# Cross-attention with layer norms, feed-forward block and a chunked recurrence

A Trainium2 kernel in raw Bass, and a series of changes to it. Each change is traced through the code, then its result is given.

Each phase is one block in which the engines run their own programs and only semaphores order them. In `normalize_and_project` the sync engine loads row blocks into the single buffer `x_in`, loads weights into the two slots of `w_raw`, and stores results from rings of four slots. The Vector engine takes the statistics, normalizes into `x_norm` and splits weights into high and low F32R parts and takes the low parts of activations and column outputs, while GpSimd computes `rstd` and ScalarE rounds the high parts of activations and copies results out. TensorE turns `x_norm`, multiplies each beta vector into the bank `beta_ps`, and sums three high/low products per `kc` into one of four `acc` banks. The loops peel the first and last trips and run the middle ones with a register index, so waits are written as counts in the block number.

## The inputs

The reference program's inputs, by name, type and shape:

~~~text
x: float32 [2, 1024, 512]
ctx_1024: float32 [2, 2048, 512]
itok_BxS2_4_31999: int32 [2, 2048]
ctxb_2048x64: float32 [2, 2048, 64]
L0_xattn_Wq: float32 [512, 512]
L0_xattn_Wkv: float32 [1024, 512]
L0_xattn_Wo: float32 [512, 512]
L0_xattn_bo: float32 [512]
L0_xattn_ln_q_g: float32 [512]
L0_xattn_ln_q_b: float32 [512]
L0_xattn_ln_kv_g: float32 [512]
L0_xattn_ln_kv_b: float32 [512]
L0_xattn_W1: float32 [2048, 512]
L0_xattn_b1: float32 [2048]
L0_xattn_W2: float32 [512, 2048]
L0_xattn_b2: float32 [512]
L1_xattn_A: float32 [64, 64]
L1_xattn_Bmat: float32 [512, 64]
L1_xattn_Cmat: float32 [64, 512]
L1_xattn_W_in: float32 [512, 512]
L1_xattn_b_in: float32 [512]
L1_xattn_W_qkv: float32 [1536, 512]
L1_xattn_b_qkv: float32 [1536]
L1_xattn_W_o: float32 [512, 512]
L1_xattn_b_o: float32 [512]
L1_xattn_W_prog: float32 [512, 64]
L1_xattn_b_prog: float32 [512]
L1_xattn_g1: float32 [512]
L1_xattn_beta1: float32 [512]
L1_xattn_g2: float32 [512]
L1_xattn_beta2: float32 [512]
~~~

## The kernel

This version passes the check below. Parts that the changes do not touch are left out, as marked.

~~~python
import concourse.bass as bass
from concourse import mybir
from contextlib import ExitStack
F32 = mybir.dt.float32
F32R = mybir.dt.float32r
ALU = mybir.AluOpType
ACT = mybir.ActivationFunctionType
AX = mybir.AxisListType
P = 128
B, NQ, NK, D = 2, 1024, 2048, 512
KC = D // P
DFF = 4 * D
FC = DFF // P
H0, HD0 = 16, 32
H1, HD1 = 8, 64
S = 64
PP = 64
TB = 512
RT = TB // P
QB = NQ // TB
KB = NK // TB
KT = NK // P
EPS = 1e-5
VECTORS = [("ln_q_g", KC), ("ln_q_b", KC), ("ln_kv_g", KC), ("ln_kv_b", KC), ("bo", KC), ("b1", FC), ("b2", KC),
           ("g1", KC), ("beta1", KC), ("g2", KC), ("beta2", KC), ("b_in", KC), ("bq", KC), ("bk", KC), ("bv", KC),
           ("b_o", KC), ("b_prog", KC)]
COL = {}
for _name, _n in VECTORS:
    COL[_name] = (sum(n for _, n in COL.values()), _n)
NCOLS = sum(n for _, n in VECTORS)
class Ctx:
    last = None
    def __init__(self, nc, phase):
        self.nc, self.phase, self.stack = nc, phase, ExitStack()
        self.sems, self.sem_stack = [], ExitStack()
    def __enter__(self):
        self.before = Ctx.last
        return self
    def __exit__(self, *a):
        if self.before:
            self.before[1].close()
        Ctx.last = (self.sems, self.sem_stack)
        return self.stack.__exit__(*a)
    def sb(self, name, shape, dt=F32):
        return self.stack.enter_context(self.nc.sbuf_tensor(f"{self.phase}_{name}", shape, dt))
    def bank(self, name, n=1):
        return self.stack.enter_context(self.nc.psum_tensor(f"{self.phase}_{name}", [P, n * TB], F32))
    def sem(self, name):
        self.sems.append(self.sem_stack.enter_context(self.nc.semaphore(f"{self.phase}_{name}")))
        return self.sems[-1]
    def clear_last(self, pool):
        if self.before:
            for sem in self.before[0]:
                pool.sem_clear(sem)
def wait(eng, sem, value):
    if not isinstance(value, int) or value > 0:
        eng.wait_ge(sem, value)
def wait_apart(eng, sem, value, passed):
    wait(eng, sem, value)
    if not isinstance(value, int):
        eng.sem_inc(passed, 1)
def each(eng, n, body):
    body(0)
    if n > 2:
        with eng.Fori(1, n - 1) as i:
            body(i)
    if n > 1:
        body(n - 1)
def is_last(i, n):
    return isinstance(i, int) and i == n - 1
def split3(pairs_a, pairs_b):
    return [(pairs_a[0], pairs_b[0]), (pairs_a[0], pairs_b[1]), (pairs_a[1], pairs_b[0])]
class Kept:
    def __init__(self, nc, stack):
        def sb(name, shape, dt=F32):
            return stack.enter_context(nc.sbuf_tensor(f"kept_{name}", shape, dt))
# ... lines 77 to 85 left out
    def col(self, name, j, n=1):
        first = COL[name][0] + j
        return self.cols[:, first:first + n]
    def bias_of(self, weight, j, n=1):
        first = weight.biascol + j
        return self.bias[:, first:first + n]
# ... lines 92 to 101 left out
            def _(sp):
                sp.dma_start(K.cols[:, :], A["cols"]).then_inc(loaded, 16)
                sp.dma_start(wprog[:, :], A["wprogT"]).then_inc(loaded, 16)
                sp.dma_start(probs[:, :, :], A["probsT"].rearrange("b p n -> p b n")).then_inc(probs_loaded, 16)
# ... lines 106 to 117 left out
            def _(pe):
                pe.wait_ge(loaded, 32)
                pe.wait_ge(summed, B)
                for m in range(KC):
                    pe.matmul(mod_ps[:, m * B:(m + 1) * B], wprog[:, m * P:(m + 1) * P], total[:, :],
                              start=True, stop=True).then_inc(multiplied, 1)
# ... lines 124 to 133 left out
    def __init__(self, name, src, gain, beta, extra, biascol):
        self.name, self.src, self.gain, self.beta, self.extra, self.biascol = name, src, gain, beta, extra, biascol
def normalize_and_project(nc, phase, K, rows, nblocks, row_weights, col_weights):
    weights = [w for w, *_ in row_weights] + [w for w, *_ in col_weights]
    NW = len(weights)
    groups = [("rows", n, rt) for n in range(len(row_weights)) for rt in range(RT)]
    groups += [("cols", n, m) for n in range(len(col_weights)) for m in range(KC)]
    NG, NR, NM = len(groups), len(row_weights) * RT, len(col_weights) * KC
    TURN_AT = max(NR, NG // 2)
    RING = 4
    def each_block(eng, body):
        def two(pair):
            for half in range(2):
                body(2 * pair + half, half)
        each(eng, nblocks // 2, two)
    with Ctx(nc, phase) as c:
        w_raw = c.sb("w_raw", [P, 2, KC, D])
        w_hi = [c.sb(f"{w.name}_hi", [P, KC, D], F32R) for w in weights]
        w_lo = [c.sb(f"{w.name}_lo", [P, KC, D], F32R) for w in weights]
        x_in = c.sb("x_in", [P, RT, D])
        x_norm = c.sb("x_norm", [P, RT, D])
        xt_hi = c.sb("xt_hi", [P, 2, KC, TB], F32R)
        xt_lo = c.sb("xt_lo", [P, 2, KC, TB], F32R)
        stats = c.sb("stats", [P, RT, 6])
        mv = c.sb("mv", [P, RT, 2])
        var_eps = c.sb("var_eps", [P, RT])
        rstd = c.sb("rstd", [P, RT])
        out_rows = c.sb("out_rows", [P, RING, D])
        out_hi = c.sb("out_hi", [P, RING, TB], F32R)
        out_lo = c.sb("out_lo", [P, RING, TB], F32R)
        turned = [c.bank(f"turned{i}") for i in range(2)]
        acc = [c.bank(f"acc{i}") for i in range(RING)]
        beta_ps = c.bank("beta_ps")
        w_rounded, w_split, beta_done, bias_kept = (
            c.sem(x) for x in ("w_rounded", "w_split", "beta_done", "bias_kept"))
        w_loaded = [c.sem(f"w_loaded{i}") for i in range(2)]
        x_loaded, stats_done, aggregated, eps_done, rstd_done, norm_done = (
            c.sem(x) for x in ("x_loaded", "stats_done", "aggregated", "eps_done", "rstd_done", "norm_done"))
        turned_done, hi_done, lo_done = (c.sem(x) for x in ("turned_done", "hi_done", "lo_done"))
        acc_done = c.sem("acc_done")
        passed = c.sem("passed")
        rows_ready, hi_ready, lo_ready = c.sem("rows_ready"), c.sem("hi_ready"), c.sem("lo_ready")
        rows_stored = [c.sem(f"rows_stored{i}") for i in range(RING)]
        cols_stored = [c.sem(f"cols_stored{i}") for i in range(RING)]
        with nc.Block() as block:
            @block.sync
            def _(sp):
                sp.dma_start(x_in[:, :, :], rows[0, :, :, :]).then_inc(x_loaded, 16)
                for n, w in enumerate(weights):
                    if n >= 2:
                        sp.wait_ge(w_split, n - 1)
                        sp.wait_ge(beta_done, n - 1)
                    sp.dma_start(w_raw[:, n % 2], w.src).then_inc(w_loaded[n % 2], 16)
                    if n == min(1, NW - 1):
                        sp.wait_ge(norm_done, RT)
                        sp.dma_start(x_in[:, :, :], rows[1, :, :, :]).then_inc(x_loaded, 16)
                def body(i, half):
                    for r in range(NR):
                        _, n, rt = groups[r]
                        sp.wait_ge(rows_ready, NR * i + r + 1)
                        sp.dma_start(row_weights[n][1][i, :, rt, :], out_rows[:, r % RING, :]).then_inc(rows_stored[r % RING], 16)
                    if not isinstance(i, int) or i + 2 < nblocks:
                        sp.wait_ge(norm_done, RT * (i + 1) + RT)
                        sp.dma_start(x_in[:, :, :], rows[i + 2, :, :, :]).then_inc(x_loaded, 16)
                    for k in range(NM):
                        _, n, m = groups[NR + k]
                        sp.wait_ge(lo_ready, NM * i + k + 1)
                        sp.dma_start(col_weights[n][1][:, m, i, :], out_hi[:, k % RING, :].bitcast(F32)).then_inc(cols_stored[k % RING], 16)
                        sp.dma_start(col_weights[n][2][:, m, i, :], out_lo[:, k % RING, :].bitcast(F32)).then_inc(cols_stored[k % RING], 16)
                each_block(sp, body)
                for slot in range(RING):
                    if NR:
                        sp.wait_ge(rows_stored[slot], 16 * (NR // RING) * nblocks)
                    sp.wait_ge(cols_stored[slot], 32 * (NM // RING) * nblocks)
            @block.gpsimd
            def _(pool):
                c.clear_last(pool)
                def body(i):
                    wait(pool, norm_done, RT * i)
                    wait_apart(pool, aggregated, RT * i + RT, passed)
                    pool.tensor_scalar(var_eps[:, :], mv[:, :, 1], EPS, None, ALU.add).then_inc(eps_done, 1)
                    pool.wait_ge(eps_done, i + 1)
                    pool.tensor_tensor(rstd[:, :], var_eps[:, :], K.halfpow[:, :], ALU.pow).then_inc(rstd_done, 1)
                each(pool, nblocks, body)
            @block.vector
            def _(dve):
                def split_weight(n, w):
                    dve.wait_ge(w_loaded[n % 2], 16 * (n // 2) + 16)
                    for kc in range(KC):
                        gain = K.col(w.gain, kc)
                        dve.tensor_scalar(w_hi[n][:, kc, :], w_raw[:, n % 2, kc, :], gain, None,
                                          ALU.mult).then_inc(w_rounded, 1)
                    for kc in range(KC):
                        gain = K.col(w.gain, kc)
                        dve.wait_ge(w_rounded, KC * n + kc + 1)
                        ins = dve.scalar_tensor_tensor(out=w_lo[n][:, kc, :], in0=w_raw[:, n % 2, kc, :], scalar=gain,
                                                       in1=w_hi[n][:, kc, :].bitcast(F32), op0=ALU.mult, op1=ALU.subtract)
                    ins.then_inc(w_split, 1)
                def keep_bias(n, w):
                    dve.wait_ge(beta_done, NW)
                    kept = K.bias[:, w.biascol:w.biascol + KC]
                    if w.extra is None:
                        dve.tensor_copy(kept, beta_ps[:, KC * n:KC * n + KC]).then_inc(bias_kept, 1)
                    else:
                        dve.tensor_tensor(kept, beta_ps[:, KC * n:KC * n + KC],
                                          K.col(w.extra, 0, KC), ALU.add).then_inc(bias_kept, 1)
                def norm(i):
                    dve.wait_ge(x_loaded, 16 * i + 16)
                    for rt in range(RT):
                        dve.bn_stats(stats[:, rt, :], x_in[:, rt, :]).then_inc(stats_done, 1)
                    for rt in range(RT):
                        wait_apart(dve, stats_done, RT * i + rt + 1, passed)
                        dve.bn_aggr(mv[:, rt, :], stats[:, rt, :]).then_inc(aggregated, 1)
                    dve.wait_ge(rstd_done, i + 1)
                    wait(dve, turned_done, KC * i)
                    for rt in range(RT):
                        dve.tensor_scalar(x_norm[:, rt, :], x_in[:, rt, :], mv[:, rt, 0:1], rstd[:, rt:rt + 1],
                                          ALU.subtract, ALU.mult).then_inc(norm_done, 1)
                norm(0)
                split_weight(0, weights[0])
                def low_parts(i, half):
                    for kc in range(KC):
                        dve.wait_ge(hi_done, KC * i + kc + 1)
                        dve.tensor_tensor(xt_lo[:, half, kc, :], turned[kc % 2][:, :], xt_hi[:, half, kc, :].bitcast(F32),
                                          ALU.subtract).then_inc(lo_done, 1)
                low_parts(0, 0)
                for n in range(1, NW):
                    split_weight(n, weights[n])
                for n, w in enumerate(weights):
                    keep_bias(n, w)
                dve.wait_ge(bias_kept, NW)
                def body(i, half):
                    if not is_last(i, nblocks):
                        norm(i + 1)
                    for k in range(NM):
                        if k == TURN_AT - NR and not is_last(i, nblocks):
                            low_parts(i + 1, 1 - half)
                        _, n, m = groups[NR + k]
                        dve.wait_ge(hi_ready, NM * i + k + 1)
                        wait(dve, cols_stored[k % RING], 32 * (NM // RING * i + k // RING))
                        dve.scalar_tensor_tensor(out=out_lo[:, k % RING, :], in0=acc[(NR + k) % RING][:, :],
                                                 scalar=K.bias_of(col_weights[n][0], m),
                                                 in1=out_hi[:, k % RING, :].bitcast(F32), op0=ALU.add,
                                                 op1=ALU.subtract).then_inc(lo_ready, 1)
                each_block(dve, body)
            @block.scalar
            def _(act):
                def high_parts(i, half):
                    for kc in range(KC):
                        act.wait_ge(turned_done, KC * i + kc + 1)
                        if kc == 0:
                            wait(act, acc_done, NG * (i - 1))
                        act.activation(xt_hi[:, half, kc, :], turned[kc % 2][:, :], ACT.Copy).then_inc(hi_done, 1)
                high_parts(0, 0)
                def body(i, half):
                    for r in range(NR):
                        act.wait_ge(acc_done, NG * i + r + 1)
                        wait(act, rows_stored[r % RING], 16 * (NR // RING * i + r // RING))
                        act.activation(out_rows[:, r % RING, :], acc[r % RING][:, :], ACT.Copy).then_inc(rows_ready, 1)
                    for k in range(NM):
                        _, n, m = groups[NR + k]
                        if k == TURN_AT - NR and not is_last(i, nblocks):
                            high_parts(i + 1, 1 - half)
                        if k == 0 and isinstance(i, int) and i == 0:
                            act.wait_ge(bias_kept, NW)
                        act.wait_ge(acc_done, NG * i + NR + k + 1)
                        wait(act, cols_stored[k % RING], 32 * (NM // RING * i + k // RING))
                        act.activation(out_hi[:, k % RING, :], acc[(NR + k) % RING][:, :], ACT.Identity,
                                       bias=K.bias_of(col_weights[n][0], m)).then_inc(hi_ready, 1)
                each_block(act, body)
            @block.tensor
            def _(pe):
                def multiply_beta(n, w):
                    pe.wait_ge(w_loaded[n % 2], 16 * (n // 2) + 16)
                    for m in range(KC):
                        for kc in range(KC):
                            ins = pe.matmul(beta_ps[:, KC * n + m:KC * n + m + 1], w_raw[:, n % 2, kc, m * P:(m + 1) * P],
                                            K.col(w.beta, kc), start=(kc == 0), stop=(kc == KC - 1))
                    ins.then_inc(beta_done, 1)
                def turn(i):
                    pe.wait_ge(norm_done, RT * i + RT)
                    for kc in range(KC):
                        if kc >= 2:
                            pe.wait_ge(lo_done, KC * i + kc - 1)
                        else:
                            wait(pe, lo_done, KC * i + kc - 1)
                        for rt in range(RT):
# ... lines 321 to 323 left out
                turn(0)
                def body(i, half):
                    pe.wait_ge(lo_done, KC * i + KC)
                    for g, (kind, n, m) in enumerate(groups):
                        if isinstance(i, int) and i == 0 and m == 0:
                            here = n if kind == "rows" else n + len(row_weights)
                            if here < len(row_weights):
                                multiply_beta(here, weights[here])
                            elif here == len(row_weights):
                                for later in range(here, NW):
                                    multiply_beta(later, weights[later])
                            pe.wait_ge(w_split, here + 1)
                        if g == TURN_AT and not is_last(i, nblocks):
                            turn(i + 1)
                        if g >= RING:
                            back = g - RING
                            if back < NR:
                                pe.wait_ge(rows_ready, NR * i + back + 1)
                            else:
                                pe.wait_ge(lo_ready, NM * i + back - NR + 1)
                        else:
                            wait(pe, lo_ready, NM * i + g - RING + 1)
                        step = 0
                        for kc in range(KC):
                            if kind == "rows":
                                parts = split3((xt_hi[:, half, kc, m * P:(m + 1) * P], xt_lo[:, half, kc, m * P:(m + 1) * P]),
                                               (w_hi[n][:, kc, :], w_lo[n][:, kc, :]))
                            else:
                                nn = len(row_weights) + n
                                parts = split3((w_hi[nn][:, kc, m * P:(m + 1) * P], w_lo[nn][:, kc, m * P:(m + 1) * P]),
                                               (xt_hi[:, half, kc, :], xt_lo[:, half, kc, :]))
                            for lhsT, rhs in parts:
                                ins = pe.matmul(acc[g % RING][:, :], lhsT, rhs, start=(step == 0), stop=(step == 3 * KC - 1))
                                step += 1
                        ins.then_inc(acc_done, 1)
                each_block(pe, body)
class Layer:
    def __init__(self, heads, hd, stacks, max_rows, bufs, pe_units):
        self.heads, self.hd, self.stacks, self.max_rows, self.bufs = heads, hd, stacks, max_rows, bufs
        self.pe_units = pe_units
        self.nh = P // hd
        self.scale = hd ** -0.5
# ... lines 366 to 368 left out
def attention(nc, phase, K, layer, k, q, v, out, qblocks, v_bias):
    NH, HD, QPS, NBUF = layer.nh, layer.hd, len(qblocks), layer.bufs
    BODY = B * QPS
    NM = NH * RT * KB
    RING = 3
    SHIFT = 3 - NM % RING
    R = NM + SHIFT
    S_UNIT = 3
    CHUNKS = 4
    FINISH = range(S_UNIT + 2, S_UNIT + CHUNKS + 4)
    SHIFT_UNIT = KT - 2
    share = [4 if u in FINISH else 5 for u in range(SHIFT_UNIT)] + [0, 0]
    m_upto = [NM * sum(share[:u]) // sum(share) for u in range(KT + 1)]
    NBLK = KC * BODY
    NLOAD = sum(len(kp) + len(qp) for _, kp, qp, _ in layer.stacks)
    QC = QPS * TB
    parts = {"hi": 0, "lo": 1}
    WIDTH = NH * TB
    POOLED = [u for u in range(KT) if u not in layer.pe_units]
    NA = len(POOLED) - 1
    with Ctx(nc, phase) as c:
        k_st = [c.sb(f"k_stack{n}", [rows, B, NH, NK], F32R) for n, (rows, *_) in enumerate(layer.stacks)]
        q_st = [c.sb(f"q_stack{n}", [rows, B, NH, QC], F32R) for n, (rows, *_) in enumerate(layer.stacks)]
        v_sb = c.sb("v", [P, B, KT, P])
        probs = c.sb("probs", [P, NBUF, WIDTH])
# ... lines 394 to 419 left out
        def place(j):
            return j // QPS % B, j % QPS
        pairs = work[:, :].rearrange("p (b t) -> p b t", t=TB)
        def use(n, x):
            return SHIFT + n * R + x, (SHIFT + x) % RING
        def uses(n):
            if is_last(n, NBLK):
                return []
            found = [(u, "max", m) for u in range(SHIFT_UNIT) for m in range(m_upto[u], m_upto[u + 1])]
            return found + [(SHIFT_UNIT, "shift", 0)]
        def pooled_upto(n, u):
            n, u = (n, u) if u >= 0 else (n - 1, u + KT)
            return NA * n + max(1, POOLED.index(u)) if u in POOLED else None
        def before(g, j):
            return (g, j - 1) if j > 0 else (g - 1, BODY - 1)
        def after(g, j):
            return (g, j + 1) if j < BODY - 1 else (g + 1, 0)
        with nc.Block() as block:
            @block.sync
            def _(sp):
                def load(g, b):
                    for n, (rows, kp, qp, _) in enumerate(layer.stacks):
                        for first, part in kp:
                            src = k[parts[part]][:, g, b * KB:(b + 1) * KB, :].rearrange("(h p) n t -> p h (n t)", p=HD)
# ... lines 444 to 451 left out
                def shift(j, at):
                    b, qb = place(j)
                    sp.wait_ge(small_free, at + SHIFT)
                    dst = q_st[-1][layer.stacks[-1][3]:layer.stacks[-1][3] + 1, b, :, qb * TB:(qb + 1) * TB]
                    for h in range(NH):
                        sp.dma_start(dst[:, h, :].bitcast(F32).rearrange("o (t c) -> o t c", t=RT),
                                     top_row[h * RT:(h + 1) * RT, :].bitcast(F32)).then_inc(shift_loaded, 16)
                def store(n, j, g):
                    b, qb = place(j)
                    wait_apart(sp, out_ready, n + 1, passed)
                    for part, src in ((0, out_hi), (1, out_lo)):
                        sp.dma_start(out[part][:, g, b * QB + qblocks[qb], :],
                                     src[:, j % 2, :].bitcast(F32)).then_inc(out_stored[j % 2], 16)
# ... lines 465 to 467 left out
                shift(0, 0)
                def body(g):
                    for j in range(BODY):
                        n = g * BODY + j
                        b, qb = place(j)
                        first = isinstance(g, int) and g == 0
                        if qb == 0 and b == 0 and not first:
                            sp.wait_ge(pv_done, KT * n)
                            load(g, B - 1)
                        if qb == 0 and b > 0 and not is_last(g, KC):
                            sp.wait_ge(pv_done, KT * n)
                            load(g + 1, b - 1)
                        if j > 0:
                            store(n - 1, j - 1, g)
                        elif not first:
                            store(n - 1, BODY - 1, g - 1)
                        if not is_last(n, NBLK):
                            at = use(n, NM)[0]
                            shift((j + 1) % BODY, at)
                each(sp, KC, body)
                store(NBLK - 1, BODY - 1, KC - 1)
                for i in range(2):
                    sp.wait_ge(out_stored[i], 32 * (NBLK // 2))
            @block.scalar
            def _(act):
                def keep_outs(n):
                    act.wait_ge(pv_done, KT * (n + 1))
                    wait(act, out_normed, n)
                    act.activation(outs_kept[:, :], outs[:, :], ACT.Copy).then_inc(outs_read, 1)
                def keep_sums(n):
                    act.wait_ge(sums_done, n + 1)
                    wait(act, recip_done, CHUNKS * n)
                    act.activation(sums_kept[:, :], sum_ps[:, :], ACT.Copy).then_inc(sums_read, 1)
                def body(g):
                    for j in range(BODY):
                        n = g * BODY + j
                        for u in range(KT):
                            U = KT * n + u
                            if not (isinstance(n, int) and n == 0):
                                if u == 1:
                                    keep_outs(n - 1)
                                elif u == S_UNIT + 1:
                                    keep_sums(n - 1)
                            for h in range(NH):
                                act.wait_ge(scores_ready, NH * U + h + 1)
                                if h == 0:
                                    wait(act, pv_done, U - NBUF + 1)
                                    added = pooled_upto(n, u - NBUF)
                                    if added is not None:
                                        wait(act, pooled, added)
                                act.activation(probs[:, (KT * j + u) % NBUF, h * TB:(h + 1) * TB],
                                               scores[(NH * u + h) % 4], ACT.Exp, scale=layer.scale).then_inc(probs_ready, 1)
                each(act, KC, body)
                keep_outs(NBLK - 1)
                keep_sums(NBLK - 1)
            @block.gpsimd
            def _(pool):
                c.clear_last(pool)
                rows, shift_row = layer.stacks[-1][0], layer.stacks[-1][3]
                if rows > shift_row + 1:
                    pool.memset(k_st[-1][shift_row:rows].bitcast(F32), 0.0)
                    pool.memset(q_st[-1][shift_row:rows].bitcast(F32), 0.0).then_inc(cleared, 1)
                    pool.wait_ge(cleared, 1)
                pool.memset(k_st[-1][shift_row:shift_row + 1].bitcast(F32), -1.0).then_inc(ready, 1)
                def body(g):
                    for j in range(BODY):
                        n = g * BODY + j
                        acc = sums[:, j % 2, :]
                        for i in range(1, NA + 1):
                            u = POOLED[i]
                            pool.wait_ge(probs_ready, NH * (KT * n + u + 1))
                            if i == 1:
                                wait(pool, sums_done, n - 1)
                                old = probs[:, (KT * j + POOLED[0]) % NBUF, :]
                            else:
                                pool.wait_ge(pooled, NA * n + i - 1)
                                old = acc
                            pool.tensor_tensor(acc, old, probs[:, (KT * j + u) % NBUF, :], ALU.add).then_inc(pooled, 1)
                each(pool, KC, body)
            @block.vector
            def _(dve):
                def take_max(m, at, slot):
                    dve.wait_ge(small_full, at + 1)
                    dve.tensor_reduce(maxima[:, m // KB, m % KB:m % KB + 1], small[slot], AX.X,
                                      ALU.max).then_inc(small_free, 1)
                def take_shift(n, at, slot):
                    dve.wait_ge(small_full, at + SHIFT)
                    wait(dve, shift_loaded, 16 * NH * n)
                    dve.tensor_copy(top_row[:, :], small[slot][0:NH * RT, 0:P]).then_inc(small_free, SHIFT)
                def take_top(at):
                    dve.wait_ge(small_free, at)
                    dve.tensor_reduce(top[:, :], maxima[:, :, :], AX.X, ALU.max).then_inc(top_done, 1)
                def finish(g, j, step):
# ... lines 561 to 568 left out
                    elif step == CHUNKS:
# ... lines 570 to 574 left out
                        dve.tensor_scalar(out_hi[:, jj, :], normed[:, :], bias, None, ALU.add).then_inc(out_rounded, 1)
                    else:
                        dve.wait_ge(out_rounded, n + 1)
                        dve.scalar_tensor_tensor(out=out_lo[:, jj, :], in0=normed[:, :], scalar=bias,
# ... lines 579 to 587 left out
                take_shift(0, 0, 0)
                def body(g):
                    for j in range(BODY):
                        n = g * BODY + j
                        for u in range(KT):
                            mine = [(x, kind, m) for x, (unit, kind, m) in enumerate(uses(n)) if unit == u]
                            for i, (x, kind, m) in enumerate(mine):
                                if i < NH:
                                    take(n, x, kind, m)
                            if u in FINISH and not (isinstance(n, int) and n == 0):
                                finish(*before(g, j), u - FINISH[0])
                            for x, kind, m in mine[NH:]:
                                take(n, x, kind, m)
                            if u == SHIFT_UNIT - 1 and not is_last(n, NBLK):
                                take_top(use(n, NM)[0])
                def take(n, x, kind, m):
                    if kind == "max":
                        take_max(m, *use(n, x))
                    else:
                        take_shift(n + 1, *use(n, x))
                each(dve, KC, body)
                for step in range(len(FINISH)):
                    finish(KC - 1, BODY - 1, step)
            @block.tensor
            def _(pe):
                def product_for_max(g, j, m, bank):
                    b, qb = place(j)
                    h, qt, kb = m // KB // RT, m // KB % RT, m % KB
                    if m == 0 and qb == 0:
                        pe.wait_ge(set_loaded[b], 16 * NLOAD * (g + 1))
                    rows = layer.max_rows
                    q0 = qb * TB + qt * P
                    return pe.matmul(bank, q_st[0][0:rows, b, h, q0:q0 + P],
                                     k_st[0][0:rows, b, h, kb * TB:(kb + 1) * TB], start=True, stop=True)
                def next_max(n, g, j, x, m):
                    at, slot = use(n, x)
                    wait(pe, small_free, at - RING + 1)
                    product_for_max(*after(g, j), m, small[slot]).then_inc(small_full, 1)
                def turn_shift(n, at, slot):
                    pe.wait_ge(top_done, n + 1)
                    wait(pe, small_free, at - RING + 1)
                    pe.transpose(small[slot][0:NH * RT, 0:P], top[:, :], K.ident[:, :]).then_inc(small_full, SHIFT)
                def multiply_v(g, j, kt):
                    n, (b, qb) = g * BODY + j, place(j)
                    U = KT * n + kt
# ... lines 633 to 649 left out
                def multiply_sums(g, j):
                    n = g * BODY + j
                    pe.wait_ge(pooled, NA * (n + 1))
                    if not layer.pe_units:
                        wait(pe, sums_read, n)
                    for h in range(NH):
                        ins = pe.matmul(sum_ps[h * HD:(h + 1) * HD, :], K.ones[:, 0:HD],
                                        sums[:, j % 2, h * TB:(h + 1) * TB], start=not layer.pe_units, stop=True)
                    ins.then_inc(sums_done, 1)
                pe.wait_ge(ready, 1)
# ... lines 660 to 667 left out
                def body(g):
                    for j in range(BODY):
                        n = g * BODY + j
                        b, qb = place(j)
                        for u in range(KT):
                            U = KT * n + u
                            mine = [(x, kind, m) for x, (unit, kind, m) in enumerate(uses(n)) if unit == u]
                            maxes = [(x, m) for x, kind, m in mine if kind == "max"]
                            shifts = [x for x, kind, _ in mine if kind == "shift"]
                            for x in shifts:
                                turn_shift(n + 1, *use(n, x))
                            for h in range(NH):
                                for x, m in maxes[h:h + 1]:
                                    next_max(n, g, j, x, m)
                                X = NH * U + h
                                wait(pe, probs_ready, X - 1 if h % 2 else X - 3)
                                if u == 0 and h == 0:
                                    pe.wait_ge(shift_loaded, 16 * NH * (n + 1))
                                for s, (rows, *_) in enumerate(layer.stacks):
                                    ins = pe.matmul(scores[(NH * u + h) % 4], k_st[s][0:rows, b, h, u * P:(u + 1) * P],
                                                    q_st[s][0:rows, b, h, qb * TB:(qb + 1) * TB],
                                                    start=(s == 0), stop=(s == len(layer.stacks) - 1))
                                ins.then_inc(scores_ready, 1)
                            for x, m in maxes[NH:]:
                                next_max(n, g, j, x, m)
                            if u > 0:
                                multiply_v(g, j, u - 1)
                            elif not (isinstance(n, int) and n == 0):
                                multiply_v(*before(g, j), KT - 1)
                            if u == S_UNIT and not (isinstance(n, int) and n == 0):
                                multiply_sums(*before(g, j))
                each(pe, KC, body)
                multiply_v(KC - 1, BODY - 1, KT - 1)
                multiply_sums(KC - 1, BODY - 1)
def project_and_add(nc, phase, K, w_src, a, residual, bias, out):
    NB = B * QB
    RING = 4
# ... lines 705 to 720 left out
                def load(i):
                    for part in range(2):
                        sp.dma_start(a_sb[part][:, i % 2].bitcast(F32), a[part][:, :, i, :]).then_inc(loaded[i % 2], 16)
                    sp.dma_start(res[:, i % 2], residual[:, :, i, :]).then_inc(loaded[i % 2], 16)
# ... lines 725 to 735 left out
            def _(pool):
                c.clear_last(pool)
# ... lines 738 to 772 left out
def feed_forward(nc, phase, K, w1_src, w2_src, x, out):
    NB = B * QB
    LAG = 2
    RING = 3
    with Ctx(nc, phase) as c:
# ... lines 778 to 798 left out
        PER = KC
        NPC = 2 * FC // PER
        def raw_src(q):
            return w1_src[:, :, q // 2 * D:(q // 2 + 1) * D] if q % 2 == 0 else w2_src[:, q // 2 * PER:(q // 2 + 1) * PER, :]
        def split_part(q, k, part):
            return w1[part][:, k, q // 2 * D:(q // 2 + 1) * D] if q % 2 == 0 else w2[part][:, q // 2 * PER + k, :]
        with nc.Block() as block:
            @block.sync
# ... lines 807 to 834 left out
            def _(pool):
                c.clear_last(pool)
# ... lines 837 to 924 left out
SL = 16
SC = NQ // SL
SN = B * SC
ALIKE = 2.0 ** -19
def normalize_features(nc, phase, K, x, gain, beta, w_src, extra, biascol, out, recurrence=None):
    NB = B * QB
    W = P if recurrence else D
    MO = W // P
    with Ctx(nc, phase) as c:
# ... lines 934 to 966 left out
        with nc.Block() as block:
            @block.sync
            def _(sp):
                if recurrence:
                    sp.dma_start(w_in[:, :, :], recurrence["w_in"].rearrange("(c p) i -> p c i", p=P)).then_inc(w_loaded, 16)
                    sp.dma_start(bmat[:, :, :], recurrence["bmat"].rearrange("(c p) s -> p c s", p=P)).then_inc(w_loaded, 16)
                    sp.dma_start(side[:, S:P], recurrence["aT"]).then_inc(w_loaded, 16)
                else:
                    sp.dma_start(w_raw[:, :, :], w_src).then_inc(w_loaded, 16)
                for i in range(NB):
                    if i >= 2:
                        sp.wait_ge(centred_done, KC * (i - 1))
                    sp.dma_start(x_sb[:, i % 2], x[:, :, i, :]).then_inc(loaded[i % 2], 16)
                if not recurrence:
                    for i in range(NB):
                        for m in range(KC):
# ... lines 983 to 988 left out
            def _(pool):
                c.clear_last(pool)
            @block.scalar
            def _(act):
                def square(i):
                    for kc in range(KC):
                        act.wait_ge(centred_done, KC * i + kc + 1)
                        if i and kc == 0:
                            act.wait_ge(var_done, i)
                        act.activation(squared[:, kc, :], centred[:, i % 2, kc, :], ACT.Square).then_inc(squared_done, 1)
                def root(i):
                    act.wait_ge(eps_done, i + 1)
                    act.activation(std[:, :], var_eps[:, :], ACT.Sqrt).then_inc(std_done, 1)
# ... lines 1002 to 1004 left out
                for i in range(NB):
# ... lines 1006 to 1016 left out
                    for m in range(MO):
                        act.wait_ge(acc_done, MO * i + m + 1)
                        if recurrence:
                            b, run = i // QB, i % QB * (TB // SL)
                            act.activation(K.drive[:, 1:SL + 1, b, run:run + TB // SL],
                                           acc[i % 4][:, :].rearrange("p (r l) -> p l r", l=SL), ACT.Identity,
                                           bias=bias).then_inc(hi_ready, 1)
                        else:
                            if i:
                                act.wait_ge(stored[m], 32 * i)
# ... lines 1027 to 1108 left out
                def mean(i):
                    pe.wait_ge(loaded[i % 2], 16 * (i // 2 + 1))
                    if i:
                        pe.wait_ge(centred_done, KC * i)
                    for kc in range(KC):
                        ins = pe.matmul(mean_ps[:, :], K.ones[:, :], x_sb[:, i % 2, kc, :], start=(kc == 0), stop=(kc == KC - 1))
                    ins.then_inc(mean_done, 1)
# ... lines 1116 to 1168 left out
def recur(nc, phase, K, aT):
    BK = TB // SN
# ... lines 1171 to 1189 left out
            def _(sp):
                sp.dma_start(a_raw[:, :], aT).then_inc(a_loaded, 16)
                sp.wait_ge(a_loaded, 16)
# ... lines 1193 to 1197 left out
                def steps(p):
                    for l in range(SL):
                        dve.wait_ge(tanh_done, SL * p + l + 1)
                        dve.scalar_tensor_tensor(out=h[:, l + 1, :, :], in0=th[:, l % 2, :], scalar=1.0,
                                                 in1=z[0:S, l * SN:(l + 1) * SN], op0=ALU.add,
                                                 op1=ALU.mult).then_inc(h_done, 1)
                def begin(p):
                    dve.wait_ge(h_done, SL * p)
                    dve.tensor_copy(h[:, 0, :, 1:SC], h[:, SL, :, 0:SC - 1]).then_inc(begun, 1)
# ... lines 1207 to 1235 left out
                def steps(p):
                    for l in range(SL):
                        act.wait_ge(z_done, SL * p + l + 1)
                        act.activation(th[:, l % 2, :], z[0:S, l * SN:(l + 1) * SN], ACT.Tanh,
                                       scale=0.5).then_inc(tanh_done, 1)
# ... lines 1241 to 1248 left out
            def _(pool):
                c.clear_last(pool)
                pool.memset(pick[:, :], 0.0).then_inc(picked, 1)
                pool.wait_ge(picked, 1)
                pool.affine_select(out=pick[:, :], in_=pick[:, :], compare_op=ALU.not_equal, fill=1.0,
                                   base=-S, pattern=[[-1, S]], channel_multiplier=1).then_inc(picked, 1)
# ... lines 1255 to 1280 left out
def give_out(nc, phase, K, cmat, x3, out):
    NB = B * QB
    RING = 4
# ... lines 1284 to 1301 left out
                def load(i):
                    sp.dma_start(x_sb[:, i % 2], x3[:, :, i, :]).then_inc(loaded[i % 2], 16)
# ... lines 1304 to 1314 left out
            def _(pool):
                c.clear_last(pool)
                pool.memset(c_low[S:P, :].bitcast(F32), 0.0).then_inc(c_cleared, 1)
# ... lines 1318 to 1355 left out
def build(nc, A):
    def scratch(name, shape, dt=F32):
        return nc.dram_tensor(name, shape, dt, kind="Internal").ap()
# ... lines 1359 to 1365 left out
    def w_view(ap):
        return ap.rearrange("(c p) o -> p c o", p=P)
# ... lines 1368 to 1372 left out
    with ExitStack() as stack:
        K = Kept(nc, stack)
# ... lines 1375 to 1397 left out
    def T(a):
        return np.ascontiguousarray(a.T)
# ... lines 1400 to 1415 left out
def kernel(**inputs):
# ... lines 1417 to 1421 left out
    for name, a in layout(inputs).items():
        a = np.ascontiguousarray(a)
        arrays[name] = a
        A[name] = nc.dram_tensor(name, a.shape, mybir.dt.from_np(a.dtype), kind="ExternalInput").ap()
    A["outT"] = nc.dram_tensor("outT", (P, KC, B * QB, TB), F32, kind="ExternalOutput").ap()
# ... lines 1427 to 1430 left out
~~~

## The check

Each version is built for the chip and then run in the instruction-level simulator with its race detector on. The run must end, and the outputs must be finite and agree with the reference within bounds. A version can fail by a data race (a PSUM bank conflict among them), a semaphore race, a deadlock, NaN or inf, wrong values, a read of memory that it has not written, or a refusal by the build. The simulator fills memory that was never written with NaN and refuses most reads of bytes that still belong to an earlier tile.

## Change 1, to the kernel above

~~~diff
--- before.py
+++ after.py
@@ -26,7 +26,8 @@
            ("b_o", KC), ("b_prog", KC)]
 COL = {}
 for _name, _n in VECTORS:
-    COL[_name] = (sum(n for _, n in COL.values()), _n)
+    COL[_name] = sum(n for _, n in COL.values()) if COL else 0
+    COL[_name] = (COL[_name], _n)
 NCOLS = sum(n for _, n in VECTORS)
 class Ctx:
     last = None
@@ -184,17 +185,14 @@
                         sp.wait_ge(w_split, n - 1)
                         sp.wait_ge(beta_done, n - 1)
                     sp.dma_start(w_raw[:, n % 2], w.src).then_inc(w_loaded[n % 2], 16)
-                    if n == min(1, NW - 1):
-                        sp.wait_ge(norm_done, RT)
-                        sp.dma_start(x_in[:, :, :], rows[1, :, :, :]).then_inc(x_loaded, 16)
                 def body(i, half):
+                    if not is_last(i, nblocks):
+                        sp.wait_ge(norm_done, RT * i + RT)
+                        sp.dma_start(x_in[:, :, :], rows[i + 1, :, :, :]).then_inc(x_loaded, 16)
                     for r in range(NR):
                         _, n, rt = groups[r]
                         sp.wait_ge(rows_ready, NR * i + r + 1)
                         sp.dma_start(row_weights[n][1][i, :, rt, :], out_rows[:, r % RING, :]).then_inc(rows_stored[r % RING], 16)
-                    if not isinstance(i, int) or i + 2 < nblocks:
-                        sp.wait_ge(norm_done, RT * (i + 1) + RT)
-                        sp.dma_start(x_in[:, :, :], rows[i + 2, :, :, :]).then_inc(x_loaded, 16)
                     for k in range(NM):
                         _, n, m = groups[NR + k]
                         sp.wait_ge(lo_ready, NM * i + k + 1)
~~~

The sync engine's load of rows[1] leaves the weight loop and that of rows[i + 2] leaves the middle of body; each body but the last now opens by loading rows[i + 1], and COL is built in two statements. Two things are to be checked: whether no wait in the weight loop depends on block 1 being in x_in, and whether norm(i) has finished reading x_in before each load overwrites it.

The weight loop waits only on `w_split` and `beta_done`, each for n - 1. On the Vector engine every `split_weight` call stands before `each_block(dve, body)`, and `norm(1)` opens `body(0)`. Also in front are `norm(0)`, which reads block 0, and `low_parts(0, 0)`, which hangs on `hi_done`, that on `turn(0)`, and that on `norm_done` at RT = 4, which is block 0. On TensorE the last `multiply_beta` calls belong to g = NR and are printed ahead of `if g == TURN_AT`, with `TURN_AT` at least NR, so `turn(1)` comes after them. The loop needs nothing of block 1.

`norm(i)` ends in four `tensor_scalar` reads of `x_in`, each adding 1 to `norm_done`. They follow `rstd_done`, hence `aggregated`, hence all four `bn_stats`. `sp.wait_ge(norm_done, RT * i + RT)` therefore covers every read of block i. The load brings `x_loaded` to 16 * (i + 1) + 16, exactly what `norm(i + 1)` awaits, and `is_last` omits only the load past the end.

In `COL` the sum is evaluated before its key is inserted, so it meets only pairs.

Verdict: it passes the check.

Result: the version passed the check.

## Change 2, on top of change 1

~~~diff
--- before.py
+++ after.py
@@ -26,8 +26,7 @@
            ("b_o", KC), ("b_prog", KC)]
 COL = {}
 for _name, _n in VECTORS:
-    COL[_name] = sum(n for _, n in COL.values()) if COL else 0
-    COL[_name] = (COL[_name], _n)
+    COL[_name] = (sum(n for _, n in COL.values()), _n)
 NCOLS = sum(n for _, n in VECTORS)
 class Ctx:
     last = None
@@ -185,7 +184,7 @@
                         sp.wait_ge(w_split, n - 1)
                         sp.wait_ge(beta_done, n - 1)
                     sp.dma_start(w_raw[:, n % 2], w.src).then_inc(w_loaded[n % 2], 16)
-                def body(i, half):
+                def body(i):
                     if not is_last(i, nblocks):
                         sp.wait_ge(norm_done, RT * i + RT)
                         sp.dma_start(x_in[:, :, :], rows[i + 1, :, :, :]).then_inc(x_loaded, 16)
@@ -198,7 +197,7 @@
                         sp.wait_ge(lo_ready, NM * i + k + 1)
                         sp.dma_start(col_weights[n][1][:, m, i, :], out_hi[:, k % RING, :].bitcast(F32)).then_inc(cols_stored[k % RING], 16)
                         sp.dma_start(col_weights[n][2][:, m, i, :], out_lo[:, k % RING, :].bitcast(F32)).then_inc(cols_stored[k % RING], 16)
-                each_block(sp, body)
+                each(sp, nblocks, body)
                 for slot in range(RING):
                     if NR:
                         sp.wait_ge(rows_stored[slot], 16 * (NR // RING) * nblocks)
~~~

The sync engine's body loses its half argument and is driven by each over nblocks instead of each_block over pairs; COL returns to one statement. Two things are to be checked: whether the ring slots and semaphore counts in body are right for any i without half, and whether is_last stops the x_in load at exactly the last block when the loop steps by single blocks.

The statements of `body` use i, r, k, n, m and rt; `half` occurs in none of them. RT, KC and RING are all 4, so NR and NM are multiples of 4 and every block begins at slot 0 of `r % RING` and `k % RING`. The waits `NR * i + r + 1` and `NM * i + k + 1` count in blocks. Each block adds 16 * (NR // RING) to a row slot's semaphore and 32 * (NM // RING) to a column slot's, which the closing waits multiply by nblocks. `half` matters where `xt_hi` and `xt_lo` are indexed, on other engines, and those still step by pairs. Their counts also use i, so differing trips meet at the same numbers.

`each` calls `body` with the integer 0, a register from 1 to nblocks - 2, and the integer nblocks - 1. `is_last` is false for a register, so its highest load is `rows[nblocks - 1]`, and true only for the final integer. With the first load, nblocks loads bring `x_loaded` to 16 * nblocks, the value the last `norm` awaits.

Verdict: it passes the check.

Result: the version passed the check.

## Change 3, on top of change 1

~~~diff
--- before.py
+++ after.py
@@ -26,8 +26,7 @@
            ("b_o", KC), ("b_prog", KC)]
 COL = {}
 for _name, _n in VECTORS:
-    COL[_name] = sum(n for _, n in COL.values()) if COL else 0
-    COL[_name] = (COL[_name], _n)
+    COL[_name] = (sum(n for _, n in COL.values()), _n)
 NCOLS = sum(n for _, n in VECTORS)
 class Ctx:
     last = None
@@ -193,6 +192,9 @@
                         _, n, rt = groups[r]
                         sp.wait_ge(rows_ready, NR * i + r + 1)
                         sp.dma_start(row_weights[n][1][i, :, rt, :], out_rows[:, r % RING, :]).then_inc(rows_stored[r % RING], 16)
+                    if not isinstance(i, int) or i + 2 < nblocks:
+                        sp.wait_ge(norm_done, RT * (i + 1) + RT)
+                        sp.dma_start(x_in[:, :, :], rows[i + 2, :, :, :]).then_inc(x_loaded, 16)
                     for k in range(NM):
                         _, n, m = groups[NR + k]
                         sp.wait_ge(lo_ready, NM * i + k + 1)
~~~

The sync engine's body regains a load of rows[i + 2] into x_in after the row stores, while the load of rows[i + 1] at its top stays; COL returns to one statement. Two things are to be checked: whether x_loaded reaching 16 * i + 16 means that x_in holds block i, and whether no load writes x_in while norm still has to read the block there.

In the version it starts from, each block is loaded once; here `body(0)` loads `rows[1]` at its top and `rows[2]` after the row stores, and `body(1)` loads `rows[2]` again at its top. `x_loaded` thus climbs 16, 32, 48, 64 for blocks 0, 1, 2, 2. At 48 block 2 is in `x_in`, so `norm(2)` starts on the right rows. At 64 `norm(3)` could start with block 2 still there: a second fault, which lies one block further on.

The repeated load of `rows[2]` waits for `norm_done` at RT * 1 + RT = 8. `norm(1)` already brought the count to 8, and the earlier load of `rows[2]` used that same value. The column stores between them order the sync engine behind the Vector engine's `body(0)`, up to its last `lo_ready`, and no further. The next Vector work is `norm(2)`, free to run once `x_loaded` is 48, and its `bn_stats` reads `x_in` while the second load writes it. No wait separates them. These bytes repeat themselves, but the surplus count lets `norm(3)` read unordered data.

Verdict: it fails with a data race.

Result: the version failed with a data race.

~~~text
RaceCondition: Single-core race (core 0)
WRITE(ctx_x_in) without proper synchronization with prior op READ(ctx_x_in) which is DVE instruction #84, but this WRITE is only synchronized with DVE instructions through #83. The current op is SDMA packets on HWDGE queue of SP (qSPDynamicHW) engines 0,1,2,3,4,5,6,7,8,9,10,11,12,13,14,15 (#34 on engine 0).
Prior Instruction I-686 : DVE BNStats wait:S[ctx_x_loaded]>=48 out=[dt.float32@ctx_stats_set:[[24, 128], [1, 6]]] in=[dt.float32@ctx_x_in_set:[[2048, 128], [1, 512]]]  update:S[ctx_stats_done]++1
[cut]
~~~
